# A change to a kernel

A Trainium2 kernel in raw Bass. Each change is traced through the code before it is run; then its result is given, and at the end why.

## The inputs

From the reference program:

~~~python
kernel_name = 'mk_xattn_ffn_d2_seqx_r8_80cbb8'
~~~

The reference program's inputs, by name, type and shape:

~~~text
x: float32 [32, 64, 256]
ctx_2048: float32 [32, 64, 256]
mask_BxS2_ik0: int32 [32, 64]
L0_xattn_Wq: float32 [256, 256]
L0_xattn_Wg: float32 [256, 256]
L0_xattn_bg: float32 [256]
L0_xattn_Wkv: float32 [512, 256]
L0_xattn_Wo: float32 [256, 256]
L0_ffn_gate_w: float32 [8, 256]
L0_ffn_w_gate: float32 [8, 128, 256]
L0_ffn_w_up: float32 [8, 128, 256]
L0_ffn_w_down: float32 [8, 256, 128]
L0_ffn_sh_gate: float32 [256, 256]
L0_ffn_sh_up: float32 [256, 256]
L0_ffn_sh_down: float32 [256, 256]
L0_ffn_se_gate_w: float32 [1, 256]
L1_xattn_Wq: float32 [256, 256]
L1_xattn_bq: float32 [256]
L1_xattn_Wk: float32 [256, 256]
L1_xattn_bk: float32 [256]
L1_xattn_Wv: float32 [256, 256]
L1_xattn_bv: float32 [256]
L1_xattn_Wo: float32 [256, 256]
L1_xattn_bo: float32 [256]
L1_xattn_ln_gamma: float32 [256]
L1_xattn_ln_beta: float32 [256]
L1_xattn_residual_scale: float32 []
L1_ffn_W0: float32 [1024, 256]
L1_ffn_bias0: float32 [1024]
L1_ffn_W1: float32 [256, 1024]
L1_ffn_bias1: float32 [256]
~~~

## The kernel

This version passes the check below. Parts that the changes do not touch are left out, as marked.

~~~python
from contextlib import ExitStack
import numpy as np
import concourse.bass as bass
from concourse import mybir
F32 = mybir.dt.float32
F32R = mybir.dt.float32r
F16 = mybir.dt.float16
I32 = mybir.dt.int32
U32 = mybir.dt.uint32
ALU = mybir.AluOpType
ACT = mybir.ActivationFunctionType
AXIS = mybir.AxisListType
P = 128
BATCHES, SEQ, D = 32, 64, 256
TOKENS = BATCHES * SEQ
TILES = TOKENS // P
# ... lines 17 to 22 left out
EXPERTS, EH = 8, 128
# ... lines 24 to 33 left out
BLOCKS, TAIL = 40, 8
BPAIRS = BLOCKS // 2
GROUPS_SH = TOKENS // 512
RANK_AT, TOTAL_AT = 280, 312
LOAD = 4
# ... lines 39 to 44 stand in the diff
ROUTES = EXPERTS + 2
ROUTER_AT = 2 * EXPERTS * EH + 2 * SH
LN_BASE = (0, None, TILES, 2 * TILES)
# ... lines 48 to 52 left out
W1_COLS = 2 * EXPERTS * EH + 2 * SH + EXPERTS + 2
# ... lines 54 to 60 left out
L1_COLS = L1_W1 + NFF * D
L1_CHUNK = L1_COLS // TILES
ARENA_R = 5120
# ... lines 64 to 70 stand in the diff
class Slot:
    def __init__(self, at, ring, count, pair=None):
        self.at, self.ring, self.count = at, ring, count
        self.pair = at // 2 if isinstance(at, int) else pair
    def tile(self, ahead):
        t = self.at + ahead
        if isinstance(t, int) and not 0 <= t < self.count:
            return None
        return t, (self.ring + ahead) % 2
# ... lines 80 to 84 left out
def after(eng, sem, t, back=0, base=0, per=1, extra=0):
# ... lines 86 to 90 left out
def build(nc, A, out):
    xs_d = nc.dram_tensor("xs_rows", (XROWS, D), F32, kind="Internal").ap()
    ys_d = nc.dram_tensor("ys_rows", (BLOCKS * P, D), F32, kind="Internal").ap()
    with ExitStack() as ctx:
# ... lines 95 to 159 left out
        PS = ctx.enter_context(nc.psum_tensor("PS", [P, 8, 512], F32))
# ... lines 161 to 184 left out
        place = raw[:, 2148:2276].rearrange("p (t e) -> p t e", e=EXPERTS)
        picked = raw[:, 2276:2532].rearrange("p (k t e) -> p k t e", k=2, e=EXPERTS)
        _, hid, _, cmp, zeros = carve(af, [512, 3 * 512, 3584, 896, D])
        hid = hid.rearrange("p (r n) -> p r n", r=3)
        cmp = cmp[:, 0:2 * BLOCKS * EXPERTS].rearrange("p (r b e) -> p r b e", r=2, e=EXPERTS)
        hTh, hTl = (w[:, 0:2048].rearrange("p (r m n) -> p r m n", r=2, m=2) for w in (w0h, w0l))
        _, gub, _, xb = carve(af, [512, 512, 1024, 2048])
        xb = xb.rearrange("p (r b n) -> p r b n", r=4, b=2)
        gub = gub.rearrange("p (r b n) -> p r b n", r=2, b=2)
# ... lines 194 to 262 left out
        def ln_rstd_step(pool, t):
            r = t % 2
            pool.wait_ge(ln_moment, t + 1)
            nc.gpsimd.tensor_tensor(ve[:, r:r + 1], mv[:, r, 1:2], eps[:, 0:1], ALU.add).then_inc(ln_var, 1)
# ... lines 267 to 270 left out
        def ln_norm(dve, t):
# ... lines 272 to 275 left out
            nc.vector.tensor_scalar(mx16[:, r, :], x[:, t, :], mv[:, r, 0:1], rstd[:, r:r + 1],
                                    ALU.subtract, ALU.mult).then_inc(xn_ready, 1)
# ... lines 278 to 305 left out
        def in_ring(eng, sems, t, r, before=0):
# ... lines 307 to 331 left out
        def ffn_pieces(t):
            at = t * FFN_CHUNK
            for part, (a, b) in enumerate(FFN_PARTS):
                first, last = max(a, at), min(b, at + FFN_CHUNK)
                if first < last:
                    yield part, slice(first - a, last - a), slice(first - at, last - at)
        def weights_hi_step(act, turn, t, r):
            in_ring(act, w_in, t, r, 8 * turn)
            if turn == 0:
                for part, to, at in ffn_pieces(t):
                    last = nc.scalar.activation(wfh[part][:, to], raw[:, r * FFN_CHUNK + at.start:r * FFN_CHUNK + at.stop],
# ... lines 343 to 347 left out
        def weights_lo_step(pool, turn, t, r):
            after(pool, w_hi, t, 0, TILES * turn)
            if turn == 0:
                for part, to, at in ffn_pieces(t):
                    last = nc.gpsimd.tensor_tensor(
                        wfl[part][:, to], raw[:, r * FFN_CHUNK + at.start:r * FFN_CHUNK + at.stop],
                        wfh[part][:, to].bitcast(F32), ALU.subtract)
# ... lines 355 to 359 left out
        S0 = {n: sem("s0_" + n) for n in (
            "kv_psum", "q_psum", "g_psum", "k_parts", "v_ready", "q_parts", "gate_tanh", "k_ready", "q_ready",
            "ktv_psum", "s_ready", "attn_psum", "den", "z", "az", "ag_ready", "agT_psum", "agT_hi", "agT_lo",
            "o_psum")}
        R = {n: sem("route_" + n) for n in (
# ... lines 365 to 373 stand in the diff
            "sums", "cn_ready", "cnT_psum", "cnT_hi", "cnT_lo", "o_psum", "delta", "x_moments", "d_moments",
            "shifted", "normed", "scaled", "beta")}
        S3 = {n: sem("s3_" + n) for n in (
            "x_ready", "h_psum", "gelu", "d_ready", "o_psum", "e16", "o_ready")}
        stored = [sem("stored0"), sem("stored1")]
        @block.sync
        def _(sp):
# ... lines 381 to 420 left out
            def load_ctx_pair(p):
                if p == 0:
                    sp.wait_ge(ctx_lo, TILES)
                elif p == 1:
                    sp.wait_ge(S1["h_lo"], 2 * GROUPS_SH)
# ... lines 426 to 434 left out
            places = {}
# ... lines 436 to 441 left out
            def load_block(j):
                if j % LOAD == 0:
                    load_places(j)
                if j >= 4:
                    sp.wait_ge(E["T"], j - 3)
                for b, row in enumerate(places.pop(j)):
                    load(xb[:, j % 4, b, :], xs_d[bass.ds(row, P), :], x_block_in[j % 4])
            def store_block(j):
                sp.wait_ge(E["y_out"], j + 1)
# ... lines 451 to 480 left out
        def _(pool):
# ... lines 482 to 491 left out
            def route_rstd(u):
                pool.wait_ge(R["moments"], 2 * u + 2)
                nc.gpsimd.tensor_tensor(r_ve[:, u:u + 1], r_mv[:, u, 1:2], eps[:, 0:1], ALU.add).then_inc(R["shift"], 1)
# ... lines 495 to 579 left out
            def add_beta(t):
                pool.wait_ge(xn_ready, LN_BASE[2] + t + 1)
                nc.gpsimd.tensor_tensor(x[:, t, :], x[:, t, :], rows[:, 3, :], ALU.add).then_inc(S2["beta"], 1)
            def add_delta(t):
                pool.wait_ge(S2["beta"], t + 1)
                pool.wait_ge(S2["scaled"], t + 1)
                nc.gpsimd.tensor_tensor(x[:, t, :], x[:, t, :], dn[:, t % 3, :], ALU.add).then_inc(x_done[2], 1)
            pool.wait_ge(E["gu"], 2 * BPAIRS)
            values_setup(6, 4)
            ctx_pair_lo(2)
            pool.wait_ge(E["y"], BPAIRS)
# ... lines 591 to 593 left out
            for r in range(2):
                pool.wait_ge(y_stored[r], 16 * BPAIRS // 2)
# ... lines 596 to 622 left out
        def _(act):
# ... lines 624 to 633 left out
            def route_norm(u):
                act.wait_ge(R["shift"], 3 * u + 3)
                if u >= 8:
                    act.wait_ge(R["T"], u - 7)
                    act.wait_ge(rows_scattered[u % 8], 32)
                nc.scalar.activation(xn2[u % 8], x[:, u, :], ACT.Identity, bias=r_shift[:, u:u + 1],
                                     scale=r_rstd[:, u:u + 1]).then_inc(R["xn"], 1)
            def route_hi(u):
                act.wait_ge(R["T"], u + 1)
                nc.scalar.activation(xT2h[:, :, u * P:(u + 1) * P],
                                     PS[:, B_T, D:2 * D].rearrange("p (c t) -> p c t", c=KC),
                                     ACT.Copy).then_inc(R["hi"], 1)
            def norm(t):
                act.wait_ge(a_shifted, 4 * (t // 2) + 4)
                act.wait_ge(xT_psum, t - 1)
                nc.scalar.activation(xn[:, t % 2, :], x[:, t, :], ACT.Identity, bias=a_shift[:, t:t + 1],
                                     scale=a_rstd[:, t:t + 1]).then_inc(xn_ready, 1)
            def attended_hi(t):
                act.wait_ge(S0["agT_psum"], t + 1)
                if t >= 2:
                    act.wait_ge(S0["o_psum"], t - 1)
                    act.wait_ge(S0["agT_lo"], t - 1)
                nc.scalar.activation(aTh[:, t % 2, :], PS[:, B_TA, 0:D], ACT.Copy).then_inc(S0["agT_hi"], 1)
            def slot0(s):
                if s.at >= 1 and (tile := s.tile(1)):
                    if s.at >= 5:
                        act.wait_ge(R["T"], s.at - 4)
                    after(act, S0["g_psum"], tile[0], 2)
# ... lines 662 to 687 left out
                if tile := s.tile(0):
                    t, r = tile
                    after(act, S0["g_psum"], t)
                    after(act, S0["ag_ready"], t, 2)
                    nc.scalar.activation(thg[:, r, :], PS[:, B_GO, 0:D], ACT.Tanh,
                                         scale=0.5).then_inc(S0["gate_tanh"], 1)
# ... lines 694 to 698 left out
            def shared_tanh(q):
                act.wait_ge(S1["g_psum"], q + 1)
                if q < 3:
                    act.wait_ge(S0["k_ready"], TILES)
# ... lines 703 to 721 stand in the diff
            route_hi(TILES - 3)
            route_norm(TILES - 1)
            shared_hi(1)
            shared_tanh(2)
            route_hi(TILES - 2)
            route_hi(TILES - 1)
# ... lines 728 to 732 left out
            for q in range(4, 2 * GROUPS_SH):
                shared_tanh(q)
                shared_hi(q)
            def block_x_hi(j):
                act.wait_ge(E["T"], j + 1)
# ... lines 738 to 749 stand in the diff
                    act.wait_ge(E["y"], j - 1)
                nc.scalar.activation(bhh[:, j % 2, :], PS[:, E_H, 0:2 * EH], ACT.Copy).then_inc(E["h_hi"], 1)
            def block_out(j):
                act.wait_ge(E["y"], j + 1)
# ... lines 754 to 757 left out
                nc.scalar.activation(yb[:, j % 2, :], PS[:, E_Y[j % 2], :], ACT.Copy).then_inc(E["y_out"], 1)
            def ctx_pair_hi(p):
                act.wait_ge(ctx_in[p % 2], 8 * TILES + 16 * (p // 2 + 1))
                if p == 2:
                    act.wait_ge(E["gu"], 2 * BPAIRS)
                elif p >= 3:
                    act.wait_ge(S2["v_psum"], p - 2)
                nc.scalar.activation(by_tile(cT_pair[p % 3][0]), by_chunk(p), ACT.Copy).then_inc(ctx_hi, 1)
            def keys(p):
                act.wait_ge(S2["k_psum"], p + 1)
                act.wait_ge(setup_v, 8)
                for c in range(KC):
                    for h in range(2):
                        nc.scalar.activation(
                            kb[p][:, :, c, :, h, :],
                            PS[:, X_K[p % 2], c * 2 * P:(c + 1) * 2 * P].rearrange("p (r b k) -> p r b k", r=2, b=2),
                            ACT.Identity, bias=bkm[:, c, h:h + 1], scale=headmask[:, h:h + 1],
                        ).then_inc(S2["kb_ready"], 1)
            for j in range(2):
# ... lines 777 to 783 stand in the diff
                    block_h_hi(j - 1)
                if j >= 2:
# ... lines 786 to 790 left out
                if j == BPAIRS:
                    ctx_pair_hi(2)
            def norm_x(t):
# ... lines 794 to 796 left out
                nc.scalar.activation(xn[:, t % 2, :], x[:, t, :], ACT.Identity, bias=sj[:, t, 0:1],
                                     scale=rj[:, t, 0:1]).then_inc(xn_ready, 1)
            def queries(p):
# ... lines 800 to 802 left out
                for c in range(KC):
                    for j in range(2):
                        nc.scalar.activation(
                            qb[:, :, c, :, j, :],
                            PS[:, X_Q, c * 2 * P:(c + 1) * 2 * P].rearrange("p (r b q) -> p r b q", r=2, b=2),
                            ACT.Identity, bias=bqm[:, c, j:j + 1], scale=headmask[:, 2 + j:3 + j],
# ... lines 809 to 855 left out
            def attended_hi2(t):
                act.wait_ge(S2["cnT_psum"], t + 1)
                if t >= 2:
                    act.wait_ge(S2["o_psum"], t - 1)
                    act.wait_ge(S2["cnT_lo"], t - 1)
                nc.scalar.activation(aTh[:, t % 2, :], PS[:, X_T, D:2 * D], ACT.Copy).then_inc(S2["cnT_hi"], 1)
            def delta(t):
                act.wait_ge(S2["o_psum"], t + 1)
                if t >= 2:
                    act.wait_ge(S2["normed"], t - 1)
                nc.scalar.activation(dl[:, t % 2, :], PS[:, X_O, 0:D], ACT.Copy, scale=rs[:, 0:1]).then_inc(S2["delta"], 1)
            def delta_normed(t):
# ... lines 868 to 871 left out
                nc.scalar.activation(dn[:, t % 3, :], dl[:, t % 2, :], ACT.Identity, bias=sj[:, at, 1:2],
                                     scale=rj[:, at, 1:2]).then_inc(S2["normed"], 1)
# ... lines 874 to 901 left out
        def _(dve):
# ... lines 903 to 964 left out
            def route_lo(u):
                at = slice(u * P, (u + 1) * P)
                dve.wait_ge(R["hi"], u + 1)
                nc.vector.tensor_tensor(xT2l[:, :, at], PS[:, B_T, D:2 * D].rearrange("p (c t) -> p c t", c=KC),
                                        xT2h[:, :, at].bitcast(F32), ALU.subtract).then_inc(R["lo"], 1)
            def route_scores(u):
                dve.wait_ge(R["psum"], u + 1)
                parts = PS[:, B_TA, D:D + 2 * ROUTES].rearrange("p (k n) -> p n k", k=2)
                nc.vector.tensor_reduce(route_sc[:, u, :], parts, AXIS.X, ALU.add).then_inc(R["scores"], 1)
            def route_top(u):
                dve.wait_ge(R["scores"], u + 1)
                nc.vector.max(top_v[:, u, :], route_sc[:, u, 0:EXPERTS]).then_inc(R["top"], 1)
                dve.wait_ge(R["top"], 2 * u + 1)
                nc.vector.max_index(top_i[:, u, :], top_v[:, u, :], route_sc[:, u, 0:EXPERTS]).then_inc(R["top"], 1)
            def choose(b):
                done, tiles = R["member"], slice(b * PER_BATCH, (b + 1) * PER_BATCH)
                wide4 = [P, 2, PER_BATCH, EXPERTS]
                dve.wait_ge(R["top"], 2 * (b + 1) * PER_BATCH)
# ... lines 983 to 990 left out
                nc.vector.tensor_tensor(member[:, tiles, :], picks[:, 0, tiles, :], picks[:, 1, tiles, :],
                                        ALU.add).then_inc(done, 1)
            def carry_over(b):
# ... lines 994 to 997 left out
                nc.vector.tensor_reduce(into[:, :], member[:, 0:b * PER_BATCH, :].rearrange("p t e -> p e t"), AXIS.X,
                                        ALU.add).then_inc(R["carry"], 1)
            def places(b):
                done, tiles = R["place"], slice(b * PER_BATCH, (b + 1) * PER_BATCH)
                rank = PS[:, B_TA, RANK_AT:RANK_AT + PER_BATCH * EXPERTS].rearrange("p (t e) -> p t e", e=EXPERTS)
                dve.wait_ge(R["rank_psum"], b + 1)
                nc.vector.scalar_tensor_tensor(out=place[:, tiles, :], in0=wide(iota8, 1, PER_BATCH), scalar=float(REGION),
                                               in1=rank, op0=ALU.mult, op1=ALU.add).then_inc(done, 1)
                dve.wait_ge(done, 4 * b + 1)
                nc.vector.tensor_tensor(picked[:, :, tiles, :], picks[:, :, tiles, :],
                                        place[:, tiles, :].unsqueeze(1).to_broadcast([P, 2, PER_BATCH, EXPERTS]),
                                        ALU.mult).then_inc(done, 1)
                dve.wait_ge(done, 4 * b + 2)
                nc.vector.tensor_reduce(posf[:, :, tiles], picked[:, :, tiles, :], AXIS.X, ALU.add).then_inc(done, 1)
                dve.wait_ge(done, 4 * b + 3)
                nc.vector.tensor_copy(posi[:, :, tiles], posf[:, :, tiles]).then_inc(done, 1)
            def attended(t):
# ... lines 1015 to 1018 left out
                nc.vector.tensor_scalar(den, at[:, :, P:VC], 1e-6, 2.0, ALU.add, ALU.mult).then_inc(S0["den"], 1)
# ... lines 1020 to 1022 left out
                nc.vector.tensor_tensor(
                    az.rearrange("p (c h e) -> p c h e", c=2, h=HPC),
                    at[:, :, 0:P].rearrange("p c (h e) -> p c h e", h=HPC),
                    hz.unsqueeze(3).to_broadcast([P, 2, HPC, HD]), ALU.mult).then_inc(S0["az"], 1)
# ... lines 1027 to 1030 left out
                nc.vector.scalar_tensor_tensor(out=ag[:, r, :], in0=thg[:, r, :], scalar=1.0, in1=az,
                                               op0=ALU.add, op1=ALU.mult).then_inc(S0["ag_ready"], 1)
            def add_attended(t):
                dve.wait_ge(S0["o_psum"], t + 1)
                nc.vector.tensor_tensor(x[:, t, :], PS[:, B_GO, D:2 * D], x[:, t, :], ALU.add).then_inc(x_done[0], 1)
            def attended_lo(t):
                dve.wait_ge(S0["agT_hi"], t + 1)
                if t >= 2:
                    dve.wait_ge(S0["o_psum"], t - 1)
                nc.vector.tensor_tensor(aTl[:, t % 2, :], PS[:, B_TA, 0:D], aTh[:, t % 2, :].bitcast(F32),
                                        ALU.subtract).then_inc(S0["agT_lo"], 1)
            def slot0(s):
# ... lines 1043 to 1054 left out
                if tile := s.tile(0):
# ... lines 1056 to 1058 left out
                    nc.vector.scalar_tensor_tensor(out=kk[:, r, :], in0=ek[:, r, :], scalar=1.0, in1=rk[:, r, :],
                                                   op0=ALU.min, op1=ALU.add).then_inc(S0["k_ready"], 1)
                if tile := s.tile(-1):
                    attended(tile[0])
                if s.ring == 0 and s.tile(0):
                    after(dve, S0["q_parts"], s.pair)
                    after(dve, S0["attn_psum"], s.at, 1)
                    nc.vector.scalar_tensor_tensor(out=qq, in0=eq, scalar=1.0, in1=rq,
                                                   op0=ALU.min, op1=ALU.add).then_inc(S0["q_ready"], 1)
                if tile := s.tile(0):
# ... lines 1069 to 1071 left out
                    for b in range(2):
                        last = nc.vector.tensor_tensor(smat[:, r, b, :], PS[:, B_S + b, 0:2 * VC], blockmask[:, :],
                                                       ALU.mult)
                    last.then_inc(S0["s_ready"], 1)
                if tile := s.tile(-5):
                    route_scores(tile[0])
                if s.at % PER_BATCH == 1 and s.tile(-2 * PER_BATCH - 1):
                    places(s.at // PER_BATCH - 2)
# ... lines 1080 to 1084 left out
                if tile := s.tile(-5):
                    route_top(tile[0])
                if s.at % PER_BATCH == 0 and s.tile(-2 * PER_BATCH):
                    choose(s.at // PER_BATCH - 2)
                if s.is_at(2):
# ... lines 1090 to 1103 stand in the diff
                nc.vector.tensor_tensor(hTl[:, g % 2, m, :], hid[:, q % 3, :], hTh[:, g % 2, m, :].bitcast(F32),
                                        ALU.subtract).then_inc(S1["h_lo"], 1)
            def add_shared(t):
                dve.wait_ge(S1["o_psum"], t + 1)
                if t == TILES - 1:
                    dve.wait_ge(R["xn"], TILES)
                dve.wait_ge(R["mix"], 2)
                nc.vector.scalar_tensor_tensor(out=x[:, t, :], in0=PS[:, H_O[t % 4], 0:D], scalar=mix[:, 1, t:t + 1],
                                               in1=x[:, t, :], op0=ALU.mult, op1=ALU.add).then_inc(x_shared, 1)
            totals = PS[:, B_TA, TOTAL_AT:TOTAL_AT + EXPERTS]
            def gap_step():
                nc.vector.tensor_tensor(gaps[:, 0, :], top_v[:, :, 1], top_v[:, :, 0], ALU.subtract).then_inc(R["gap"], 1)
                nc.vector.tensor_scalar(gaps[:, 1, :], route_sc[:, :, EXPERTS], -1.0, None, ALU.mult).then_inc(R["gap"], 1)
            def mixing():
                dve.wait_ge(R["gap_e"], 1)
                nc.vector.tensor_scalar(mix_d[:, :, :], gap_e[:, :, :], 2.0, 2.0, ALU.mult, ALU.add).then_inc(R["mix"], 1)
# ... lines 1120 to 1122 left out
                nc.vector.tensor_tensor(mix2[:, :], mix[:, 0, :], gap_e[:, 0, :], ALU.mult).then_inc(R["mix"], 1)
            def tails():
                dve.wait_ge(R["total_psum"], 1)
                nc.vector.scalar_tensor_tensor(out=tail_f[:, :], in0=iota8[:, :], scalar=float(REGION), in1=totals,
                                               op0=ALU.mult, op1=ALU.add).then_inc(R["tails"], 1)
                nc.vector.tensor_scalar(e_blocks[:, :], totals, 1.0 / P, None, ALU.mult).then_inc(R["table"], 1)
                dve.wait_ge(R["tails"], 1)
                nc.vector.tensor_copy(tail_i[:, :], tail_f[:, :]).then_inc(R["tails"], 1)
            def block_table():
# ... lines 1132 to 1138 left out
                nc.vector.tensor_reduce(e_blk[:, :], over, AXIS.X, ALU.add).then_inc(done, 1)
                dve.wait_ge(done, 3)
                nc.vector.tensor_tensor(upto, upto8[:, :, :], wide(e_blk, 1, EXPERTS), ALU.mult).then_inc(done, 1)
                dve.wait_ge(done, 4)
                nc.vector.tensor_reduce(e_end[:, :], upto, AXIS.X, ALU.add).then_inc(done, 1)
# ... lines 1144 to 1148 left out
                nc.vector.tensor_reduce(b_exp[:, :], past, AXIS.X, ALU.add).then_inc(done, 1)
                nc.vector.tensor_tensor(skipped, past, wide(e_blk, 1, BLOCKS), ALU.mult).then_inc(done, 1)
                dve.wait_ge(done, 7)
                nc.vector.tensor_scalar(b_hi[:, :], b_exp[:, :], EXPERTS / 2, 4.0 * EH, ALU.is_ge, ALU.mult).then_inc(done, 1)
                nc.vector.tensor_scalar(b_ex[:, :], b_exp[:, :], EXPERTS - 1.0, float(EH), ALU.min,
                                        ALU.mult).then_inc(done, 1)
                nc.vector.tensor_scalar(b_base[:, :], b_exp[:, :], REGION / P, None, ALU.mult).then_inc(done, 1)
                dve.wait_ge(done, 8)
                nc.vector.tensor_reduce(b_skip[:, :], skipped, AXIS.X, ALU.add).then_inc(done, 1)
                dve.wait_ge(done, 10)
                nc.vector.tensor_tensor(offset_i[:, :, 0], b_ex[:, :], b_hi[:, :], ALU.add).then_inc(R["words"], 1)
                nc.vector.tensor_scalar(offset_i[:, :, 1], b_ex[:, :], D / EH, None, ALU.mult).then_inc(R["words"], 1)
# ... lines 1161 to 1163 left out
                nc.vector.tensor_tensor(b_row[:, :], b_base[:, :], b_rest[:, :], ALU.add).then_inc(done, 1)
                dve.wait_ge(done, 14)
                nc.vector.tensor_scalar(row_i[:, :], b_row[:, :], float(P), None, ALU.mult).then_inc(R["rows"], 1)
            def result_places():
                done = R["first"]
                dve.wait_ge(done, 1)
                nc.vector.scalar_tensor_tensor(out=e_move[:, :], in0=iota8[:, :], scalar=-float(REGION // P),
                                               in1=e_first[:, :], op0=ALU.mult, op1=ALU.add).then_inc(done, 1)
                dve.wait_ge(done, 2)
                nc.vector.scalar_tensor_tensor(out=place, in0=wide(e_move, 1, TILES), scalar=float(P), in1=place,
                                               op0=ALU.mult, op1=ALU.add).then_inc(done, 1)
                dve.wait_ge(done, 3)
                dve.wait_ge(R["place"], 4 * TILES // PER_BATCH)
                nc.vector.tensor_tensor(picked, picks, place.unsqueeze(1).to_broadcast([P, 2, TILES, EXPERTS]),
                                        ALU.mult).then_inc(done, 1)
                dve.wait_ge(done, 4)
                nc.vector.tensor_reduce(posf[:, :, :], picked, AXIS.X,
                                        ALU.add).then_inc(done, 1)
# ... lines 1182 to 1253 stand in the diff
                dve.wait_ge(late_in, 16 * 6)
                bias_parts(rows[0:1, 1, :], 8)
            def block_x_lo(j):
                dve.wait_ge(E["x_hi"], j + 1)
# ... lines 1258 to 1269 stand in the diff
                                        ALU.subtract).then_inc(E["h_lo"], 1)
            def values(p):
                dve.wait_ge(S2["v_psum"], p + 1)
# ... lines 1273 to 1275 left out
                for b in range(2):
                    for h in range(2):
                        last = nc.vector.tensor_tensor(
                            vb[p][SEQ * h:SEQ * (h + 1), :, b, :, HD * h:HD * (h + 1)],
# ... lines 1280 to 1287 stand in the diff
                if j + 2 < BPAIRS:
                    block_x_lo(j + 2)
                if j >= 1:
# ... lines 1291 to 1295 left out
            def combine(t):
                dve.wait_ge(y_row_in[t % RING], 32 * (t // RING + 1))
                dve.wait_ge(x_shared, TILES)
                nc.vector.scalar_tensor_tensor(out=x[:, t, :], in0=gy[t % RING][:, 0, :], scalar=mix[:, 0, t:t + 1],
                                               in1=x[:, t, :], op0=ALU.mult, op1=ALU.add).then_inc(S2["x_moments"], 1)
            def combined(t):
                dve.wait_ge(S2["x_moments"], 3 * t + 1)
                dve.wait_ge(R["mix"], 3)
                nc.vector.scalar_tensor_tensor(out=x[:, t, :], in0=gy[t % RING][:, 1, :], scalar=mix2[:, t:t + 1],
                                               in1=x[:, t, :], op0=ALU.mult, op1=ALU.add).then_inc(x_done[1], 1)
# ... lines 1306 to 1343 left out
            dve.wait_ge(E["gu"], 2 * BPAIRS)
# ... lines 1345 to 1369 left out
            def sums_guarded(t):
                dve.wait_ge(S2["pv_psum"], t + 1)
                nc.vector.tensor_scalar(sums_place(t % 2, 0), sums, 1e-8, None, ALU.mult).then_inc(S2["sums"], 1)
            def sums_total(t):
                dve.wait_ge(S2["sums"], 3 * t + 1)
                nc.vector.tensor_tensor(sums_place(t % 2, 1), sums, sums_place(t % 2, 0), ALU.add).then_inc(S2["sums"], 1)
# ... lines 1376 to 1378 left out
            def normalise(t):
# ... lines 1380 to 1382 left out
                nc.vector.tensor_tensor(
                    cn[:, t % 2, :].rearrange("p (g h e) -> p g h e", g=PAIRS, h=2),
                    cx[:, :, 0:2 * HD].rearrange("p g (h e) -> p g h e", h=2),
                    sums_place(t % 2, 2).unsqueeze(3).to_broadcast([P, PAIRS, 2, HD]), ALU.mult).then_inc(S2["cn_ready"], 1)
# ... lines 1387 to 1394 left out
            def attended_lo2(t):
                dve.wait_ge(S2["cnT_hi"], t + 1)
                if t >= 2:
                    dve.wait_ge(S2["o_psum"], t - 1)
                nc.vector.tensor_tensor(aTl[:, t % 2, :], PS[:, X_T, D:2 * D], aTh[:, t % 2, :].bitcast(F32),
                                        ALU.subtract).then_inc(S2["cnT_lo"], 1)
            def gamma(t):
                dve.wait_ge(S2["normed"], t + 1)
                nc.vector.tensor_tensor(dn[:, t % 3, :], dn[:, t % 3, :], rows[:, 2, :], ALU.mult).then_inc(S2["scaled"], 1)
# ... lines 1404 to 1482 left out
        def _(pe):
            pe.wait_ge(ident_in, 16)
            def route_T(u):
                pe.wait_ge(R["xn"], u + 1)
                if u >= 1:
                    pe.wait_ge(R["lo"], u)
                for c in range(KC):
                    last = nc.tensor.transpose(PS[:, B_T, D + c * P:D + (c + 1) * P], xn2[u % 8][:, c * P:(c + 1) * P],
                                               ident[:, :])
                last.then_inc(R["T"], 1)
            def route(u):
                at = slice(u * P, (u + 1) * P)
                pe.wait_ge(R["lo"], u + 1)
                pe.wait_ge(S0["agT_lo"], min(u + 4, TILES))
                pe.wait_ge(R["weights"], 1)
                if u >= 1:
                    pe.wait_ge(R["scores"], u)
                for c in range(KC):
                    nc.tensor.matmul(PS[:, B_TA, D:D + 2 * ROUTES], xT2h[:, c, at], rw[:, c, :], start=c == 0, stop=False)
                    last = nc.tensor.matmul(PS[:, B_TA, D:D + ROUTES], xT2l[:, c, at], rwh[:, c, :], start=False,
                                            stop=c == KC - 1)
                last.then_inc(R["psum"], 1)
            def rank_members(b, scored):
                tiles = slice(b * PER_BATCH, (b + 1) * PER_BATCH)
                pe.wait_ge(R["member"], 3 * b + 3)
                pe.wait_ge(R["scores"], scored)
                pe.wait_ge(R["setup"], 4)
                rank = PS[:, B_TA, RANK_AT:RANK_AT + PER_BATCH * EXPERTS].rearrange("p (t e) -> p t e", e=EXPERTS)
                nc.tensor.matmul(rank, below[:, :], member[:, tiles, :], start=True, stop=False)
                if b >= 1:
                    pe.wait_ge(R["carry"], b)
                    nc.tensor.matmul(rank, ones[:, :], carry[:, :].unsqueeze(1).to_broadcast([P, PER_BATCH, EXPERTS]),
                                     start=False, stop=False)
                for t in range(PER_BATCH - 1):
                    last = nc.tensor.matmul(
                        rank[:, t + 1:, :], ones[:, :],
                        member[:, tiles.start + t:tiles.start + t + 1, :].to_broadcast([P, PER_BATCH - 1 - t, EXPERTS]),
                        start=False, stop=t == PER_BATCH - 2)
                last.then_inc(R["rank_psum"], 1)
            def total_members():
                pe.wait_ge(R["carry"], TILES // PER_BATCH)
                nc.tensor.matmul(PS[:, B_TA, TOTAL_AT:TOTAL_AT + EXPERTS], ones[:, :], carry_all[:, :], start=True,
                                 stop=True).then_inc(R["total_psum"], 1)
            def attention(t):
                pair, r = t // 2, t % 2
                pe.wait_ge(S0["q_ready"], pair + 1)
                pe.wait_ge(S0["s_ready"], t + 1)
                if t >= 1:
                    pe.wait_ge(S0["az"], t)
                for b in range(2):
                    for c in range(KC):
                        at = c * 2 * P + r * P + SEQ * b
                        last = nc.tensor.matmul(PS[SEQ * b:SEQ * (b + 1), B_A, c * VC:(c + 1) * VC],
                                                qq[:, at:at + SEQ], smat[:, r, b, c * VC:(c + 1) * VC],
                                                start=True, stop=True)
                last.then_inc(S0["attn_psum"], 1)
            def attended_out(t):
                pe.wait_ge(S0["agT_lo"], t + 1)
                pe.wait_ge(S0["gate_tanh"], min(t + 3, TILES))
                if t >= 1:
                    pe.wait_ge(x_done[0], t)
                for c in range(KC):
                    last = product(PS[:, B_GO, D:2 * D], aT(t % 2, c), [w[:, c, :] for w in ow], c == 0, c == KC - 1)
                last.then_inc(S0["o_psum"], 1)
# ... lines 1547 to 1554 left out
            def slot0(s):
# ... lines 1556 to 1578 left out
                if tile := s.tile(0):
# ... lines 1580 to 1587 left out
                    nc.tensor.matmul(PS[:, B_GO, 0:D], ones_r[:, :], bias_r[:, :], start=False,
                                     stop=True).then_inc(S0["g_psum"], 1)
                if tile := s.tile(-5):
                    route(tile[0])
                if tile := s.tile(0):
# ... lines 1593 to 1596 left out
                    for b in range(2):
                        for c in range(KC):
                            last = nc.tensor.matmul(PS[:, B_S + b, c * VC:(c + 1) * VC],
# ... lines 1600 to 1607 stand in the diff
                    transpose_x(pe, 0, *tile, B_T)
                if tile := s.tile(-4):
# ... lines 1610 to 1615 stand in the diff
                    if s.at >= 5:
                        pe.wait_ge(R["scores"], s.at - 4)
                    if s.at % PER_BATCH == 1 and s.tile(-2 * PER_BATCH - 1):
                        pe.wait_ge(R["place"], 4 * (s.at // PER_BATCH - 2) + 1)
                    attended_T(tile[0])
            each_slot(-2, TILES - 1, slot0)
            def shared_in(q, part):
                g, m = divmod(q, 2)
                bank, n = ((H_G, "g_psum"), (H_U, "u_psum"))[part]
                if q >= 2:
                    pe.wait_ge(S1["h"], q - 1)
                else:
                    pe.wait_ge(S0["v_ready"], TILES)
                    pe.wait_ge(S0["s_ready"], TILES)
                    pe.wait_ge(S0["q_parts"], TILES // 2)
                at = 2 * EXPERTS * EH + part * SH + m * P
                for c in range(KC):
                    last = product(PS[:, bank[q % 2], :], [w[c][:, at:at + P] for w in (wfh, wfl)],
                                   [w[:, c, g * 512:(g + 1) * 512] for w in (xT2h, xT2l)], c == 0, c == KC - 1)
                last.then_inc(S1[n], 1)
            def shared_out(t):
                g, at = t // 4, slice(t % 4 * P, (t % 4 + 1) * P)
                pe.wait_ge(S1["h_lo"], 2 * (g + 1))
                pe.wait_ge(*(((S0["az"], TILES), (x_done[0], TILES), (R["lo"], TILES), (R["table"], 1))[t]
                             if t < 4 else (x_shared, t - 3)))
                for m in range(2):
# ... lines 1642 to 1678 stand in the diff
                    for part in range(2):
                        shared_in(2 * g + 3, part)
            def block_T(j):
                pe.wait_ge(x_block_in[j % 4], 32 * (j // 4 + 1))
                if j >= 2:
                    pe.wait_ge(E["x_lo"], j - 1)
                for b in range(2):
                    for c in range(KC):
                        last = nc.tensor.transpose(PS[:, E_T[j % 2], (b * KC + c) * P:(b * KC + c + 1) * P],
                                                   xb[:, j % 4, b, c * P:(c + 1) * P], ident[:, :])
                last.then_inc(E["T"], 1)
            def block_in(j, b, at):
                pe.wait_ge(E["x_lo"], j + 1)
                if j >= 2:
                    pe.wait_ge(E["h"], j - 1)
                for c in range(KC):
                    right = [w[c][:, bass.ds(at, 5 * EH)].rearrange("p (u n) -> p u n", n=EH)[:, 0:5:4, :]
                             for w in (wfh, wfl)]
                    last = product(PS[:, E_GU[j % 2], b * 2 * EH:(b + 1) * 2 * EH],
                                   [w[:, j % 2, (b * KC + c) * P:(b * KC + c + 1) * P] for w in (bxh, bxl)], right,
                                   c == 0, c == KC - 1)
                last.then_inc(E["gu"], 1)
            def block_hT(j):
                pe.wait_ge(E["h"], j + 1)
                if j >= 1:
                    pe.wait_ge(E["h_lo"], j)
                for b in range(2):
                    last = nc.tensor.transpose(PS[:, E_H, b * EH:(b + 1) * EH], gub[:, j % 2, b, :], ident[:, :])
                last.then_inc(E["hT"], 1)
            def block_down(j, at):
# ... lines 1709 to 1714 stand in the diff
                                   [w[:, j % 2, b * P:(b + 1) * P] for w in (bhh, bhl)], right)
                last.then_inc(E["y"], 1)
            def by_feature(bank, weights, right):
# ... lines 1718 to 1723 left out
            def keys(p):
# ... lines 1725 to 1727 left out
                elif p == 1:
                    pe.wait_ge(E["h"], BPAIRS)
# ... lines 1730 to 1732 left out
            def values(p):
# ... lines 1734 to 1737 left out
                    for c in range(KC):
                        last = product(PS[:, X_V[p % 2], r * D:(r + 1) * D], [w[:, c, r * P:(r + 1) * P] for w in parts],
                                       [w[:, c, :] for w in v1w], c == 0, c == KC - 1)
# ... lines 1741 to 1749 stand in the diff
                    offset_i[0:1, 2 * j:2 * j + 2 * LOAD, :].rearrange("p b n -> p (b n)"), engines=[mybir.EngineType.PE],
                    min_val=0, max_val=DOWN_MAX, skip_runtime_bounds_check_because="the table's expert is at most 7")
# ... lines 1752 to 1757 stand in the diff
                        block_in(j, b, offsets[j][2 * b])
                if j + 2 < BPAIRS:
                    block_T(j + 2)
                if j == BPAIRS:
                    keys(0)
                if 1 <= j <= BPAIRS:
# ... lines 1764 to 1766 left out
                if j % LOAD == LOAD - 1 and j + 1 < BPAIRS:
# ... lines 1768 to 1772 left out
                by_feature(X_Q, q1w, (xTh, xTl)).then_inc(S2["q_psum"], 1)
            def normed_T(t):
# ... lines 1775 to 1780 stand in the diff
                    last = nc.tensor.transpose(PS[:, X_T, c * P:(c + 1) * P], xn[:, t % 2, c * P:(c + 1) * P], ident[:, :])
                last.then_inc(xT_psum, 1)
# ... lines 1783 to 1798 left out
            def halves_T(g):
                if g == 0:
                    pe.wait_ge(S2["q_ready"], 4 * CPAIRS)
                elif g == 1:
# ... lines 1803 to 1824 left out
            def ffn_out(g):
# ... lines 1826 to 1834 left out
                last.then_inc(S3["o_psum"], 1)
            def weighted_values(t):
                r = t % 2
                pe.wait_ge(S2["probs"], t + 1)
                if t == 0:
                    pe.wait_ge(E["y_out"], BPAIRS)
# ... lines 1841 to 1858 left out
            def output(t):
# ... lines 1860 to 1867 left out
                last.then_inc(S2["o_psum"], 1)
# ... lines 1869 to 1962 left out
~~~

## The check

Each version is built for the chip and then run in the instruction-level simulator with its race detector on. The run must end, and the outputs must be finite and agree with the reference within bounds. A version can fail by a data race, a semaphore race, a deadlock, NaN or inf, wrong values, a read of memory that it has not written, or a refusal by the build. The simulator fills memory that was never written with NaN and refuses most reads of bytes that still belong to an earlier tile. The race detector takes semaphore waits and drains, with what follows from them, as order. Queue order serves between TensorE's matmuls and transposes, except in the row-tile case below; on another engine it does not order a compute instruction's write after an earlier compute instruction's read, whatever the distance. It also counts as data races, when nothing orders them, two engines on one PSUM bank and 32-partition quadrant, reads included; two matmuls from different row tiles of one tiling mode into one bank and quadrant; and two Pool instructions in which different Q7 cores both read or both write the same 16 partitions, the cores being counted from each operand's start partition. A wait on an engine's compute instruction covers its earlier compute instructions. Most reads of SBUF or PSUM bytes last written under another tensor's name are refused, padding included.

## Change 1, to the kernel above

~~~diff
--- before.py
+++ after.py
@@ -39,6 +39,7 @@
 WEIGHTS_AT = 4
 LOAD_CTX_AT, CTX_AT = (4, 12, 14), (6, 8)
 PER_BATCH = 4
+SILU_FROM = 4
 SCATTER_AFTER = 10
 DOWN_MAX = (EXPERTS - 1) * D
 XROWS = EXPERTS * REGION + TAIL * P
@@ -64,7 +65,7 @@
 ARENA_F = 6784
 B_T, B_Q, B_GO, B_KV, B_A, B_S, B_TA = 0, 1, 2, 3, 4, 5, 7
 H_G, H_U, H_O = (3, 6), (5, 1), (4, 2, 0, 7)
-E_T, E_GU, E_H, E_Y = (0, 6), (1, 2), 3, (4, 5)
+E_T, E_GU, E_H, E_Y = (6, 5), (1, 2), 3, (4, 0)
 X_T, X_Q, X_O, X_C, X_S = 0, 3, 4, 5, (6, 1)
 X_K, X_V = (7, 2), (6, 1)
 M_T, M_H, M_O = 5, (1, 2, 3, 6), 7
@@ -365,9 +366,9 @@
             "setup", "weights_hi", "weights", "moments", "shift", "xn", "T", "hi", "lo", "psum", "scores", "top",
             "gap", "gap_e", "mix", "member", "carry", "rank_psum", "total_psum", "place", "table", "rows", "words", "tails", "first")}
         S1 = {n: sem("s1_" + n) for n in (
-            "g_psum", "u_psum", "tanh", "a", "h", "h_hi", "h_lo", "o_psum")}
+            "g_psum", "u_psum", "gate", "a", "h", "h_hi", "h_lo", "o_psum")}
         E = {n: sem("e_" + n) for n in (
-            "T", "x_hi", "x_lo", "gu", "tanh", "a", "h", "hT", "h_hi", "h_lo", "y", "y_out")}
+            "T", "x_hi", "x_lo", "gu", "silu", "h", "hT", "h_hi", "h_lo", "y", "y_out")}
         x_shared = sem("x_shared")
         S2 = {n: sem("s2_" + n) for n in (
             "ctx_lo", "zeroed", "zeroed_dve", "q_psum", "k_psum", "v_psum", "q_ready", "kb_ready", "vb_ready", "scores_psum", "clipped", "probs", "pv_psum",
@@ -703,19 +704,22 @@
                     act.wait_ge(S0["q_ready"], TILES // 2)
                 else:
                     act.wait_ge(S1["h_lo"], q - 2)
-                nc.scalar.activation(hid[:, q % 3, :], PS[:, H_G[q % 2], :], ACT.Tanh, scale=0.5).then_inc(S1["tanh"], 1)
+                if q < SILU_FROM:
+                    nc.scalar.activation(hid[:, q % 3, :], PS[:, H_G[q % 2], :], ACT.Tanh, scale=0.5).then_inc(S1["gate"], 1)
+                else:
+                    nc.scalar.activation(hid[:, q % 3, :], PS[:, H_G[q % 2], :], ACT.Silu).then_inc(S1["gate"], 1)
             def shared_hi(q):
                 g, m = divmod(q, 2)
                 act.wait_ge(S1["h"], q + 1)
                 if g >= 2:
                     act.wait_ge(S1["o_psum"], 4 * (g - 1))
                 nc.scalar.activation(hTh[:, g % 2, m, :], hid[:, q % 3, :], ACT.Copy).then_inc(S1["h_hi"], 1)
+            attended_hi(TILES - 2)
             route_hi(TILES - 5)
-            attended_hi(TILES - 2)
             route_norm(TILES - 3)
             shared_tanh(0)
+            route_hi(TILES - 4)
             attended_hi(TILES - 1)
-            route_hi(TILES - 4)
             route_norm(TILES - 2)
             shared_hi(0)
             shared_tanh(1)
@@ -738,12 +742,12 @@
                 if j >= 2:
                     act.wait_ge(E["gu"], 2 * (j - 1))
                 nc.scalar.activation(bxh[:, j % 2, :], PS[:, E_T[j % 2], :], ACT.Copy).then_inc(E["x_hi"], 1)
-            def block_tanh(j):
+            def block_silu(j):
                 act.wait_ge(E["gu"], 2 * (j + 1))
                 if j >= 2:
                     act.wait_ge(E["hT"], j - 1)
                 gate = PS[:, E_GU[j % 2], :].rearrange("p (b n) -> p b n", b=2)[:, :, 0:EH]
-                nc.scalar.activation(gub[:, j % 2, :, :], gate, ACT.Tanh, scale=0.5).then_inc(E["tanh"], 1)
+                nc.scalar.activation(gub[:, j % 2, :, :], gate, ACT.Silu).then_inc(E["silu"], 1)
             def block_h_hi(j):
                 act.wait_ge(E["hT"], j + 1)
                 if j >= 2:
@@ -777,7 +781,7 @@
                 block_x_hi(j)
             for j in range(BPAIRS + 2):
                 if j < BPAIRS:
-                    block_tanh(j)
+                    block_silu(j)
                 if j + 2 < BPAIRS:
                     block_x_hi(j + 2)
                 if 1 <= j <= BPAIRS:
@@ -1090,14 +1094,20 @@
                     setup_late()
             each_slot(0, TILES - 1, slot0)
             def gate_factor(q):
-                dve.wait_ge(S1["tanh"], q + 1)
+                dve.wait_ge(S1["gate"], q + 1)
                 nc.vector.scalar_tensor_tensor(out=hid[:, q % 3, :], in0=hid[:, q % 3, :], scalar=1.0,
                                                in1=PS[:, H_G[q % 2], :], op0=ALU.add, op1=ALU.mult).then_inc(S1["a"], 1)
             def hidden(q):
-                dve.wait_ge(S1["a"], q + 1)
                 dve.wait_ge(S1["u_psum"], q + 1)
-                nc.vector.tensor_tensor(hid[:, q % 3, :], hid[:, q % 3, :], PS[:, H_U[q % 2], :],
-                                        ALU.mult).then_inc(S1["h"], 1)
+                if q < SILU_FROM:
+                    dve.wait_ge(S1["a"], q + 1)
+                    nc.vector.tensor_tensor(hid[:, q % 3, :], hid[:, q % 3, :], PS[:, H_U[q % 2], :],
+                                            ALU.mult).then_inc(S1["h"], 1)
+                else:
+                    dve.wait_ge(S1["gate"], q + 1)
+                    nc.vector.scalar_tensor_tensor(out=hid[:, q % 3, :], in0=hid[:, q % 3, :], scalar=2.0,
+                                                   in1=PS[:, H_U[q % 2], :], op0=ALU.mult,
+                                                   op1=ALU.mult).then_inc(S1["h"], 1)
             def hidden_lo(q):
                 g, m = divmod(q, 2)
                 dve.wait_ge(S1["h_hi"], q + 1)
@@ -1182,72 +1192,68 @@
                 dve.wait_ge(done, 5)
                 nc.vector.tensor_copy(posy[:, :, :], posf[:, :, :]).then_inc(done, 1)
             last_batch = TILES // PER_BATCH - 1
+            attended_lo(TILES - 2)
             route_lo(TILES - 5)
-            attended_lo(TILES - 2)
             attended(TILES - 1)
-            route_scores(TILES - 5)
             add_attended(TILES - 2)
             route_stats(TILES - 2)
-            gate_factor(0)
+            route_scores(TILES - 5)
             route_top(TILES - 5)
             choose(last_batch - 1)
+            route_lo(TILES - 4)
+            gate_factor(0)
             attended_lo(TILES - 1)
-            route_lo(TILES - 4)
             hidden(0)
             add_attended(TILES - 1)
             route_stats(TILES - 1)
+            route_scores(TILES - 4)
             hidden_lo(0)
-            route_scores(TILES - 4)
+            gate_factor(1)
+            route_lo(TILES - 3)
             route_top(TILES - 4)
-            gate_factor(1)
             hidden(1)
-            route_lo(TILES - 3)
+            places(last_batch - 1)
             hidden_lo(1)
             route_scores(TILES - 3)
-            places(last_batch - 1)
             route_top(TILES - 3)
             gate_factor(2)
+            route_lo(TILES - 2)
             hidden(2)
-            route_lo(TILES - 2)
+            route_scores(TILES - 2)
             route_lo(TILES - 1)
+            route_top(TILES - 2)
             hidden_lo(2)
-            for t in range(TILES - 2, TILES):
-                route_scores(t)
-            for t in range(TILES - 2, TILES):
-                route_top(t)
+            gate_factor(3)
+            route_scores(TILES - 1)
+            route_top(TILES - 1)
             choose(last_batch)
             carry_over(last_batch + 1)
             gap_step()
-            gate_factor(3)
             hidden(3)
             dve.wait_ge(R["total_psum"], 1)
             places(last_batch)
             tails()
             hidden_lo(3)
             mixing()
-            gate_factor(4)
             hidden(4)
             for t in range(2):
                 add_shared(t)
             hidden_lo(4)
             for t in range(2, 4):
                 add_shared(t)
-            gate_factor(5)
             hidden(5)
             block_table()
             hidden_lo(5)
-            gate_factor(6)
             hidden(6)
             for t in range(4, 6):
                 add_shared(t)
             hidden_lo(6)
             for t in range(6, 8):
                 add_shared(t)
-            gate_factor(7)
             hidden(7)
             add_shared(8)
             hidden_lo(7)
-            for t in range(9, TILES):
+            for t in range(9, TILES - 4):
                 add_shared(t)
             def output_bias():
                 dve.wait_ge(S0["g_psum"], TILES)
@@ -1258,12 +1264,10 @@
                 nc.vector.tensor_tensor(bxl[:, j % 2, :], PS[:, E_T[j % 2], :], bxh[:, j % 2, :].bitcast(F32),
                                         ALU.subtract).then_inc(E["x_lo"], 1)
             def block_hidden(j):
-                gate, up = (PS[:, E_GU[j % 2], :].rearrange("p (b n) -> p b n", b=2)[:, :, a:a + EH] for a in (0, EH))
-                dve.wait_ge(E["tanh"], j + 1)
-                nc.vector.scalar_tensor_tensor(out=gub[:, j % 2, :, :], in0=gub[:, j % 2, :, :], scalar=1.0, in1=gate,
-                                               op0=ALU.add, op1=ALU.mult).then_inc(E["a"], 1)
-                dve.wait_ge(E["a"], j + 1)
-                nc.vector.tensor_tensor(gub[:, j % 2, :, :], gub[:, j % 2, :, :], up, ALU.mult).then_inc(E["h"], 1)
+                up = PS[:, E_GU[j % 2], :].rearrange("p (b n) -> p b n", b=2)[:, :, EH:2 * EH]
+                dve.wait_ge(E["silu"], j + 1)
+                nc.vector.scalar_tensor_tensor(out=gub[:, j % 2, :, :], in0=gub[:, j % 2, :, :], scalar=2.0, in1=up,
+                                               op0=ALU.mult, op1=ALU.mult).then_inc(E["h"], 1)
             def block_h_lo(j):
                 dve.wait_ge(E["h_hi"], j + 1)
                 nc.vector.tensor_tensor(bhl[:, j % 2, :], PS[:, E_H, 0:2 * EH], bhh[:, j % 2, :].bitcast(F32),
@@ -1280,8 +1284,11 @@
                             heads(PS[:, X_V[p % 2], :], b, h, 2),
                             heads(rows[:, 0, :], b, h, 1).to_broadcast([SEQ, 2, PAIRS, HD]), ALU.add)
                 last.then_inc(S2["vb_ready"], 1)
-            for j in range(2):
-                block_x_lo(j)
+            block_x_lo(0)
+            add_shared(TILES - 4)
+            block_x_lo(1)
+            for t in range(TILES - 3, TILES):
+                add_shared(t)
             for j in range(BPAIRS + 1):
                 if j < BPAIRS:
                     block_hidden(j)
@@ -1600,8 +1607,6 @@
                                                     kk[SEQ * b:SEQ * (b + 1), r, c * P:(c + 1) * P],
                                                     vx[r][SEQ * b:SEQ * (b + 1), c, :], start=True, stop=True)
                     last.then_inc(S0["ktv_psum"], 1)
-                if s.at % PER_BATCH == 1 and s.tile(-2 * PER_BATCH - 1):
-                    rank_members(s.at // PER_BATCH - 2, s.at - 4)
                 if tile := s.tile(2):
                     if s.at >= 5:
                         pe.wait_ge(R["lo"], s.at - 4)
@@ -1610,6 +1615,8 @@
                     if s.at + 2 >= TILES:
                         pe.wait_ge(xT_lo, TILES)
                     route_T(tile[0])
+                if s.at % PER_BATCH == 1 and s.tile(-2 * PER_BATCH - 1):
+                    rank_members(s.at // PER_BATCH - 2, s.at - 4)
                 if tile := s.tile(-2):
                     attended_out(tile[0])
                 if tile := s.tile(-1):
@@ -1642,37 +1649,39 @@
                     last = product(PS[:, H_O[t % 4], 0:D], [w[:, g % 2, m, at] for w in (hTh, hTl)],
                                    [w[:, (EXPERTS + m) * D:(EXPERTS + m + 1) * D] for w in downs], m == 0, m == 1)
                 last.then_inc(S1["o_psum"], 1)
+            attention(TILES - 1)
             pe.wait_ge(w_lo, TILES)
             shared_in(0, 0)
-            attention(TILES - 1)
+            attended_out(TILES - 2)
             route(TILES - 5)
+            route_T(TILES - 4)
             shared_in(0, 1)
-            route_T(TILES - 4)
-            attended_out(TILES - 2)
             pe.wait_ge(R["scores"], TILES - 4)
             attended_T(TILES - 1)
             shared_in(1, 0)
+            attended_out(TILES - 1)
             route(TILES - 4)
-            attended_out(TILES - 1)
             route_T(TILES - 3)
             shared_in(1, 1)
+            rank_members(TILES // PER_BATCH - 2, TILES - 3)
             shared_in(2, 0)
+            pe.wait_ge(R["place"], 4 * (TILES // PER_BATCH - 2) + 1)
             route(TILES - 3)
             route_T(TILES - 2)
-            rank_members(TILES // PER_BATCH - 2, TILES - 2)
             shared_in(2, 1)
-            pe.wait_ge(R["place"], 4 * (TILES // PER_BATCH - 2) + 1)
+            route(TILES - 2)
             route_T(TILES - 1)
-            route(TILES - 2)
+            shared_in(3, 0)
             route(TILES - 1)
-            for part in range(2):
-                shared_in(3, part)
+            shared_in(3, 1)
+            shared_in(4, 0)
             rank_members(TILES // PER_BATCH - 1, TILES)
             total_members()
-            for g in range(1, GROUPS_SH + 1):
-                if g < GROUPS_SH:
+            shared_in(4, 1)
+            for g in range(1, GROUPS_SH):
+                if 1 < g < GROUPS_SH - 1:
                     for part in range(2):
-                        shared_in(2 * g + 2, part) if 2 * g + 2 < 2 * GROUPS_SH else None
+                        shared_in(2 * g + 2, part)
                 for t in range(4 * (g - 1), 4 * g):
                     shared_out(t)
                 if 2 * g + 3 < 2 * GROUPS_SH:
@@ -1709,6 +1718,8 @@
                 pe.wait_ge(E["h_lo"], j + 1)
                 if j >= 2:
                     pe.wait_ge(E["y_out"], j - 1)
+                else:
+                    pe.wait_ge(x_shared, TILES)
                 for b in range(2):
                     right = [w[:, bass.ds(at[b], D)] for w in downs]
                     last = product(PS[:, E_Y[j % 2], b * D:(b + 1) * D],
@@ -1741,9 +1752,6 @@
                 last.then_inc(S2["v_psum"], 1)
             pe.wait_ge(R["words"], 2)
             pe.wait_ge(S1["h"], 2 * GROUPS_SH)
-            pe.wait_ge(x_shared, TILES)
-            for j in range(2):
-                block_T(j)
             offsets = {}
             def load_offsets(j):
                 _, values = nc.values_load_multi_w_load_instructions(
@@ -1752,6 +1760,10 @@
                 for k in range(LOAD):
                     offsets[j + k] = values[4 * k:4 * k + 4]
             load_offsets(0)
+            for j in range(2):
+                block_T(j)
+            for t in range(TILES - 4, TILES):
+                shared_out(t)
             for j in range(BPAIRS + 2):
                 if j < BPAIRS:
                     for b in range(2):
@@ -1775,6 +1787,8 @@
                 pe.wait_ge(xn_ready, LN_BASE[2] + t + 1)
                 if t >= 1:
                     pe.wait_ge(xT_lo, LN_BASE[2] + t)
+                else:
+                    pe.wait_ge(E["y_out"], BPAIRS)
                 if t >= 6:
                     pe.wait_ge(S2["cnT_lo"], t - 5)
                 for c in range(KC):
~~~

### Trace

1. Hunks in order.
- Constants: `SILU_FROM = 4`; `E_T` goes from (0, 6) to (6, 5); `E_Y` from (4, 5) to (4, 0). `E_GU` = (1, 2) and `H_O` = (4, 2, 0, 7) stay.
- Semaphores: S1 "tanh" becomes "gate"; E "tanh" and "a" become "silu".
- ACT: `shared_tanh` uses Silu for q ≥ 4; `block_tanh` becomes `block_silu`; the tail order of `attended_hi` and `route_hi` shifts.
- DVE: `hidden` gets a Silu arm; the tail is reordered; `block_hidden` becomes one instruction; `add_shared(12..15)` move among `block_x_lo(0)` and `block_x_lo(1)`.
- PE: `rank_members` follows `route_T` in the slot; the tail is reordered; the g loop stops at 3; `block_down` waits x_shared for j < 2.
- PE: `pe.wait_ge(x_shared, TILES)` before `block_T` is removed; `shared_out(12..15)` go after `block_T(0)` and `block_T(1)`; `normed_T(0)` gains a y_out wait.

2. Arithmetic. The old gate gives (tanh(g/2)+1)·g = 2·silu(g), then times u. The new arms give silu(g)·2.0·u, so the scale agrees, in the shared path for q ≥ 4 and in `block_hidden`. Each `scalar_tensor_tensor` has one PSUM input, `up` or H_U, and one SBUF input; the Trainium skill allows a VectorE instruction one tensor input from PSUM. No scale fault.

3. Do renamed counts still match? `gate` rises once per q, so `S1["gate"] >= q+1` is exact. `a` rises for q = 0..3, and only `gate_factor` and `hidden` at q < 4 use it in the printed lines. `silu` rises once per j. `hidden(q)` for q ≥ 4 waits gate, so `S1["h"]` still covers ACT's read of H_G. Counts close.

4. Can the PE tail lock? `attended_out(14)` needs agT_lo 15: ACT begins with `attended_hi(14)`, DVE with `attended_lo(14)`. `route(11)` needs lo 12, the second on each. `route_T(12)` needs xn 13, from the slots. `route_lo(12)` needs `route_hi(12)`, which on ACT follows `shared_tanh(0)`, needing g_psum 1, already issued. `rank_members(2, 13)` needs member 9 from `choose(2)` and scores 13 from `route_scores(12)`; both precede `places(2)` on DVE. `rank_members(3, 16)` needs `choose(3)`, which follows `gate_factor(3)`. That needs ACT's `shared_tanh(3)`, in left-out lines 728 to 732; whether a gap wait precedes it there is not visible.

5. Bank 7 in that tail. `rank_members(2, 13)` follows `route(12)` and waits scores 13, so the score reads are over. `route(13)` follows `pe.wait_ge(R["place"], 9)`, the count after places(2)'s first instruction, which is the one reading rank. `route(14)` and `route(15)` wait scores 14 and 15. `shared_out(3)` on bank 7 waits table 1, raised by `e_blocks`, the last DVE read of totals. Each reuse has its wait.

6. The g loop, GROUPS_SH = 4. `shared_in(4, ·)` is issued before the loop and needs h ≥ 3. g = 1 does outs 0..3 and `shared_in(5)`; g = 2 does `shared_in(6)`, outs 4..7 and `shared_in(7)`; g = 3 does outs 8..11. DVE has `hidden(5)` after add_shared 0..3, `hidden(6)` next, and `hidden(7)` after add_shared 7. `shared_out(7)` needs x_shared 4. All four groups are produced and the order is consistent.

7. Block start: which banks had the removed x_shared wait protected?
- Bank 6 (`E_T[0]`) was H_G of q = 7; bank 5 (`E_T[1]`) was H_U of q = 6. `pe.wait_ge(S1["h"], 8)` covers both.
- Bank 1 (`E_GU[0]`) was H_U of q = 7: the same wait.
- Bank 3 (`E_H`) was H_G of q = 6: the same wait.
- Banks 4 and 0 (`E_Y`) hold shared_out(12) and (14): `block_down(0)` and `block_down(1)` wait x_shared 16.
- Bank 2 (`E_GU[1]`) is also `H_O[1]`, the output of shared_out(13), since 13 % 4 = 1. This one needs its own trace.

8. Bank 2. PE order is block_T(0), block_T(1), shared_out(12), (13), (14), (15), then j = 0: `block_in(0, ·)`, `block_T(2)`, then j = 1: `block_in(1, ·)`. The latter writes `PS[:, E_GU[1], ...]`, bank 2. The DVE reader is `add_shared(13)`, with `in0=PS[:, H_O[t % 4], 0:D]`, bank 2, all partitions.

Is PE ordered after that read? The x_shared waits are `(x_shared, t - 3)`: 9, 10, 11, 12 for t = 12..15, so at most add_shared(11). `block_in(0)` waits x_lo 1. `block_T(2)` waits x_lo 1 and `x_block_in[2]` at 32. `block_in(1)` waits x_lo 2; its `E["h"]` wait starts at j = 2.

DVE order is `block_x_lo(0)`, `add_shared(12)`, `block_x_lo(1)`, then `add_shared(13)`, (14), (15). So x_lo = 2 covers add_shared(12) only. The count that would cover the read is x_shared 14, and the first such wait is x_shared 16 in `block_down(0)`.

9. Could another path close it? `block_hT(j)` waits `E["h"]`, which comes after add_shared(15) on DVE, but the branch `if 1 <= j <= BPAIRS:` stands after block_in(1) in the loop. `if j % LOAD == LOAD - 1` is false at j = 0. The load behind `x_block_in[2]` has in `load_block` only `load_places(j)` at j % 4 == 0, and the E["T"] wait from j = 4. SP's surrounding lines are partly left out, but no printed line ties that load to x_shared 14. The wait o_psum 14 in `add_shared(13)` orders the read after shared_out(13), not before block_in(1).

10. Does the overlap also occur in time? When `block_x_lo(1)` completes, x_lo = 2 frees block_in(1) while DVE starts add_shared(13) next. PE may still be inside block_in(0), which can hide the overlap but orders nothing. The Trainium skill's PSUM page states that two engines on one bank and quadrant collide, with no hardware arbitration, and asks for semaphore guards by bank and quadrant. Columns 0..255 are also overwritten by block_in(1) at b = 0, so the same bytes clash.

11. Remaining places. `normed_T(0)` on bank 0 now waits `E["y_out"]` BPAIRS, closing the E_Y use of bank 0. The hTh halves read by shared_out(12..15) against ACT's early `bxh` writes depend on carve lines that are left out. The gap order of step 4 is likewise unseen.

12. Weighing. Arithmetic, counts and most banks hold. The removed x_shared wait was re-established for banks 4 and 0, not for bank 2. The forecast is a data race between add_shared(13)'s read of bank 2 on DVE and block_in(1)'s write there on PE. It is present on every schedule as a missing order. A deadlock through the unseen ACT lines is only a possibility.

Verdict before the run: it fails with a data race (chance of passing: 7 in 100).

### Result

The version failed with a data race.

~~~text
PsumBankConflict: PSUM bank conflict (core 0): PE WRITE(PS) and the earlier DVE READ(PS) both use PSUM bank 2, partitions 0-31, and nothing orders them: the earlier instruction is DVE instruction #409 and engine PE is only synchronized with DVE instructions through #408.
Prior Instruction I-3874 : DVE TensorScalarPtr wait:S[route_mix]>=2 out=[dt.float32@x_set+3328:[[4096, 128], [1, 256]]] in=[dt.float32@PS_set+1024:[[4096, 128], [1, 256]], dt.float32@mix_set+29:[[32, 128], [1, 1]], dt.float32@x_set+3328:[[4096, 128], [1, 256]]] op0=AluOpType.mult reverse0=False op1=AluOpType.add reverse1=False apply_transpose=False is_tensor_scalar_addr=False is_scalar_tensor_tensor=True is_tensor_tensor_scan=False negate_second_output=False  update:S[x_shared]++1
Current Instruction I-6416 :  PE Matmult out=[dt.float32@PS_set+1024:[[4096, 128], [1, 256]]] in=[dt.float32r@wfh0_set:R[PE_tmp_6414][[2570, 128], [512, 2], [1, 128]], dt.float32r@arena_r_set+1536:[[5120, 128], [1, 128]]] start_tensor_calc=True stop_tensor_calc=False tile_size=(128, 128) tile_position=(0, 0) 
~~~

## Trying a fix

Steps 8 and 9 found this fault. The PE Matmult into PS at 1024, bank 2, is `block_in(1, 0)`, covered only through DVE #408; the `x_shared` update, DVE #409, is `add_shared(13)`. A repair can supply x_shared 14, `TILES - 2`, before `block_in(1)`.

~~~diff
--- before.py
+++ after.py
@@ -1701,4 +1701,6 @@
                 if j >= 2:
                     pe.wait_ge(E["h"], j - 1)
+                elif j == 1:
+                    pe.wait_ge(x_shared, TILES - 2)
                 for c in range(KC):
                     right = [w[c][:, bass.ds(at, 5 * EH)].rearrange("p (u n) -> p u n", n=EH)[:, 0:5:4, :]
~~~

The new wait counts `add_shared(13)`, the last reader of bank 2. It cannot lock by the printed lines: `shared_out(12)` and `shared_out(13)` are issued before the block loop, and DVE reaches `add_shared(13)` after x_lo 2 without needing `block_in(1)`. Banks 4 and 0 keep their x_shared 16 wait. What remains is a later fault that the first one hid, in the new bank assignments or in left-out lines; a pass is the more likely end. Chance of passing: 82 in 100.

The patched version passed the check.

The run confirms that waiting for x_shared 14 orders `block_in(1)` and that no later fault was hidden; the patched version was not run on a chip. The patch cures the fault and gives up only the overlap of `block_in(1)` with `add_shared(13)`. "the last reader of bank 2" holds only up to `block_in(1)`; `block_silu(1)` reads that bank later. Moving `add_shared(13)` before `block_x_lo(1)` on DVE is another mend by the printed lines, since x_lo 2 would then cover that read; it was not run.

## Why change 1 failed

The deciding rule is that two engines' accesses to one PSUM bank and quadrant must be ordered, by a semaphore wait or by what follows from one. The check states it, and the Trainium skill's PSUM page says hardware does not arbitrate and raises `PSUM_COLLISION`. Before change 1, `pe.wait_ge(x_shared, TILES)` ahead of the first `block_T` ordered every such read. The written columns also hold the unread sum, so a chip can be harmed; whether the accesses overlap in time there is not run.

The trace in hindsight. Step 8 decided it and holds, and step 9 rightly found no other path.

Steps 4, 9 and 11 leaned on left-out lines and said so. The message confirms that no unseen line, such as the SP load path, ordered the pair. The gap-order doubt of steps 4 and 11 and the `hTh` against `bxh` doubt are settled for the check: the patched version keeps those lines and passes.

To carry over. When one early semaphore wait is replaced by later, narrower ones, list every PSUM bank and quadrant the old wait guarded, and check that the first new access to each, read or write, is ordered after the last earlier access by another engine. The order may come from its own wait or from an earlier wait that it follows.
